# A change to a kernel

A Trainium2 kernel in Tile for eight cores. Each change is traced through the code before it is run; then its result is given, and at the end why.

## The inputs

From the reference program:

~~~python
kernel_name = 'mk_adj_resnorm_d1_adj_r2_fb550d'
_drawn_inputs = setup_float32
def setup_float32(seed: int=0):
    np.random.seed(seed)
    _w = jnp.asarray
    def _rec_inputs():
        import jax
        import jax.numpy as jnp
        _gk = jax.random.key(0)
        x = 7.22e-05 + 1 * jax.random.normal(jax.random.fold_in(_gk, 1), (2048, 512), jnp.float32)
        _w = (1.0 + jnp.arange(2048, dtype=jnp.float32)) ** (-0.5)
        _w = _w / _w.mean()
        _pij = jnp.clip(0.000976562 * _w[:, None] * _w[None, :], 0.0, 1.0)
        _a = jax.random.uniform(jax.random.fold_in(_gk, 2), (2048, 2048)) < _pij
        _a = jnp.logical_or(_a, jnp.swapaxes(_a, -1, -2))
        _a = jnp.logical_or(_a, jnp.eye(2048, dtype=bool))
        _af = _a.astype(jnp.float32)
        _d = jnp.maximum(_af.sum(-1), 1.0) ** (-0.5)
        _af = _af * _d[..., :, None] * _d[..., None, :]
        adj = _af
        return (x, adj)
    x, adj = _rec_inputs()
    def _L0_gnn_setup():
        import jax, jax.numpy as jnp
        import numpy as np
        N = 4096
        D = 512
        def adjacent_mat(adj):
            adj = adj + jnp.eye(adj.shape[0], dtype=adj.dtype)
            deg = jnp.sum(adj, axis=1)
            dinv = jnp.where(deg > 0, deg ** (-0.5), 0.0).astype(adj.dtype)
            return dinv[:, None] * adj * dinv[None, :]
        key = jax.random.key(0)
        k1, k2 = jax.random.split(key)
        x = jax.random.normal(k1, (N, D), dtype=jnp.float32)
        Coefficient2 = 1e-08 * jnp.ones((N, N), dtype=jnp.float32)
        A = jax.random.uniform(k2, (N, N), dtype=jnp.float32)
        return {'x': x, 'Coefficient2': Coefficient2, 'A': A}
    _L0_gnn_all = _L0_gnn_setup()
    _L0_gnn_in = {k: v for k, v in _L0_gnn_all.items() if k in ()}
    del _L0_gnn_all
    return {'x': x, 'adj': adj}
def setup_float32(seed=0):
    import zlib
    import numpy as np
    out = dict(_drawn_inputs(seed))
    spreads = {}
    factors = {}
    for name, (base, spread) in spreads.items():
        noise = np.random.default_rng([zlib.crc32(name.encode()), seed]).standard_normal(out[name].shape)
        drawn = base * np.exp(spread * noise) if base else spread * noise
        out[name] = jnp.asarray(drawn.astype(out[name].dtype))
    for name, factor in factors.items():
        out[name] = (out[name] * factor).astype(out[name].dtype)
    return out
def setup_inputs():
    return {k: jnp.asarray(v).astype(jnp.bfloat16) for k, v in setup_float32(0).items()}
~~~

## The kernel

This version passes the check below.

~~~python
import concourse.bass as bass
import concourse.tile as tile
from concourse import libnrt, mybir
from concourse.masks import make_identity
BF = mybir.dt.bfloat16
F32 = mybir.dt.float32
ALU = mybir.AluOpType
ACTF = mybir.ActivationFunctionType
AX = mybir.AxisListType
ET = mybir.EngineType
N, D, R, P, M = 2048, 512, 256, 128, 2
H = D // 2
G = [list(range(8))]
SYNC = mybir.DependencyInfo(mybir.DependencyClass.Sync, mybir.DependencyReason.DATA)
def input_shard_spec():
    return {"adj": (("core_a", "core_b", "hbm"), None)}
def kernel(tc, ins, outs):
    nc = tc.nc
    x, adj, out = ins["x"], ins["adj"], outs[0]
    with (
        tc.sbuf_pool(name="sbuf", bufs=1) as sb,
        tc.psum_pool(name="pst", bufs=4) as pst,
        tc.psum_pool(name="ps", bufs=1) as ps,
    ):
        T = lambda shape, dt, name: sb.tile(shape, dt, name=name)
        xp = [[T([P, 8, H], BF, f"x{h}{m}") for m in range(M)] for h in range(2)]
        ar = [T([P, N], BF, f"ar{m}") for m in range(M)]
        ac = [T([P, 8, R], BF, f"ac{m}") for m in range(M)]
        at = [T([P, 8, R], BF, f"at{m}") for m in range(M)]
        s = [T([P, 8, R], BF, f"s{m}") for m in range(M)]
        sd = [[T([P, R], BF, f"sd{m}{r}") for r in range(8)] for m in range(M)]
        NP = 26
        part = T([P, NP], F32, "part")
        pall = T([P, 8, NP], F32, "pall")
        w = [[T([P, H], BF, f"w{m}{h}") for h in range(2)] for m in range(M)]
        wall = [[T([P, 8, H], BF, f"wall{m}{h}") for h in range(2)] for m in range(M)]
        oa = T([P, D], BF, "oa")
        oalla = T([P, 8, D], BF, "oalla")
        ob = T([P, D], BF, "ob")
        oallb = T([P, 8, D], BF, "oallb")
        xv = x[:, :].rearrange("(r m p) d -> m p r d", p=P, m=M)
        shared = [pall[:]] + [a[:] for a in ac] + [wall[m][h][:] for m in range(M) for h in range(2)]
        shared += [oalla[:]] + [oallb[:]]
        with (
            tc.collective(replica_groups=G, shared_outs=shared, sems=15) as cc,
            tc.manual_schedule(engines={ET.PE, ET.DVE, ET.Activation, ET.SP, ET.Pool}),
        ):
            def gather(dst, src, i):
                inc = cc.remote_dma_broadcast_einops(dst, src, remote_sem=cc.sems[i], repeat="R p f -> S p R f")
                cc.wait_inc(cc.sems[i], inc, acquire=[dst])
            def swap(m):
                inc = cc.remote_dma_broadcast_einops(
                    ac[m][:],
                    ar[m][:].rearrange("p (s f) -> p s f", s=8),
                    remote_sem=cc.sems[5 + m],
                    rearrange="R p S f -> S p R f",
                )
                trig = cc.triggers[-1]
                cc.wait_inc(cc.sems[5 + m], inc, acquire=[ac[m][:]])
                return trig
            def loadx(h, m, r0, r1):
                return nc.sync.dma_start(out=xp[h][m][:, r0:r1, :], in_=xv[m][:, r0:r1, h * H : (h + 1) * H])
            def after(inst, dep):
                tc.add_manual_dep(inst.ins, dep.ins.name, SYNC, reason="order of the DMA queue")
            PIECES = [(0, 0, 1024), (0, 1024, 2048), (1, 0, 1024), (1, 1024, 1536), (1, 1536, 2048)]
            for m, c0, c1 in PIECES:
                nc.sync.dma_start(out=ar[m][:, c0:c1], in_=adj[m * P : (m + 1) * P, c0:c1])
            dz = T([P, 512], BF, "dz")
            nc.vector.memset(dz[:], 0.0)
            ones = T([P, 1], BF, "ones")
            nc.vector.memset(ones[:], 1.0)
            eps = T([P, 1], F32, "eps")
            nc.vector.memset(eps[:], 1e-5)
            warm = T([P, 1], F32, "warm")
            nc.scalar.activation(warm[:], eps[:], ACTF.Sqrt)
            ident = T([P, P], BF, "ident")
            make_identity(nc, ident[:])
            z = [[None, None], [None, None]]
            z[0] = [ps.tile([P, 512], F32, name=f"z0{m}", tag=f"z0{m}") for m in range(M)]
            dps = ps.tile([P, 512], F32, name="dps", tag="dps")
            def dummy(n, cols=512):
                for _ in range(n):
                    nc.tensor.matmul(dps[:, 0:cols], dz[:, 0:P], dz[:, 0:cols], start=True, stop=True)
            cp = ps.tile([P, M, 16], F32, name="cp", tag="cp")
            junk = T([P, 1024], BF, "junk")
            pts = [[pst.tile([P, 4, R], BF, name="pt", tag="pt") for hf in range(2)] for m in range(M)]
            def colsum(m, k0, k1):
                for k in range(k0, k1):
                    nc.tensor.matmul(
                        cp[:, m, k : k + 1], ar[m][:, k * P : (k + 1) * P], ones[:], start=True, stop=True
                    )
            def transp(m, k0, k1, par):
                for k in range(k0, k1):
                    if k % 2 in par:
                        nc.tensor.transpose(
                            pts[k % 2][k // 8][:, k // 2 % 4, m * P : (m + 1) * P],
                            ar[m][:, k * P : (k + 1) * P],
                            ident[:],
                        )
            def rowsum(m, c0, mid, c1, j):
                i = min(j, 1)
                if c1 > mid:
                    nc.scalar.activation(
                        junk[:, 0 : c1 - mid], ar[m][:, mid:c1], ACTF.Copy, accum_out=part[:, 19 + 5 * m + i : 20 + 5 * m + i]
                    )
                half = (mid - c0) // 2
                jv = T([P, half], F32, f"jv{m}{j}")
                return nc.vector.scalar_tensor_tensor(
                    jv[:],
                    ar[m][:, c0 : c0 + half],
                    0.0,
                    ar[m][:, c0 + half : mid],
                    ALU.add,
                    ALU.add,
                    accum_out=part[:, 16 + 5 * m + j : 17 + 5 * m + j],
                )
            nc.vector.memset(part[:], 0.0)
            pid_a = nc.scalar.partition_id()
            pid_p = nc.gpsimd.partition_id()
            colsum(0, 0, 8)
            transp(0, 0, 8, (0, 1))
            rowsum(0, 0, 512, 1024, 0)
            colsum(0, 8, 16)
            transp(0, 8, 16, (0, 1))
            rowsum(0, 1024, 1536, 2048, 1)
            g0 = nc.vector.tensor_copy(part[:, 0:16], cp[:, 0, :])
            colsum(1, 0, 8)
            rowsum(1, 0, 640, 1024, 0)
            colsum(1, 8, 12)
            g1 = rowsum(1, 1024, 1536, 1536, 1)
            colsum(1, 12, 16)
            rowsum(1, 1536, 1920, 2048, 2)
            nc.vector.tensor_tensor(part[:, 0:16], part[:, 0:16], cp[:, 1, :], ALU.add)
            transp(1, 0, 16, (0,))
            transp(1, 0, 16, (1,))
            swap(0)
            gather(pall[:], part[:], 0)
            after(loadx(0, 0, 0, 2), g0)
            after(loadx(0, 0, 2, 8), g1)
            dummy(2)
            cpd = ps.tile([P, 512], F32, name="cpd", tag="cp")
            nc.tensor.matmul(cpd[:], dz[:, 0:P], dz[:], start=True, stop=True)
            def add(m, r0, r1):
                q = slice(r0, r1)
                a = pts[m][0][:, q, :] if r1 <= 4 else at[m][:, q, :]
                eng = nc.gpsimd if (m, r0) in ((0, 6), (1, 4)) else nc.vector
                return eng.tensor_tensor(s[m][:, q, :], a, ac[m][:, q, :], ALU.add)
            def copy_at(m, r0, r1):
                nc.scalar.copy(at[m][:, r0:r1, :], pts[m][r0 // 4][:, r0 % 4 : r0 % 4 + r1 - r0, :])
            ga = add(0, 0, 4)
            after(swap(1), ga)
            for q in [(0, 1, 0, 2), (0, 1, 2, 5), (0, 1, 5, 8), (1, 0, 0, 4), (1, 0, 4, 8), (1, 1, 0, 4), (1, 1, 4, 8)]:
                l = loadx(*q)
                if q == (0, 1, 0, 2):
                    after(l, ga)
            copy_at(0, 4, 8)
            add(0, 6, 8)
            csum = T([P, 16], F32, "csum")
            rsum = T([P, 8, M], F32, "rsum")
            deg = T([P, 16], F32, "deg")
            msk = T([P, 16], mybir.dt.uint32, "msk")
            sq = T([P, 16], F32, "sq")
            dinv = T([P, 8, M], F32, "dinv")
            nc.vector.memset(dinv[:], 0.0)
            nc.vector.reduce_sum(csum[:], pall[:, :, 0:16].rearrange("p r k -> p k r"), AX.X)
            nc.vector.reduce_sum(rsum[:], pall[:, :, 16:26].rearrange("p r (m c) -> p r m c", m=M), AX.X)
            nc.vector.scalar_tensor_tensor(
                deg[:], csum[:], 2.0, rsum[:].rearrange("p r m -> p (r m)"), ALU.add, ALU.add
            )
            nc.scalar.activation(sq[:], deg[:], ACTF.Sqrt)
            nc.vector.tensor_single_scalar(msk[:], deg[:], 0.0, ALU.is_gt)
            add(0, 4, 5)
            nc.vector.reciprocal(sq[:], sq[:])
            nc.vector.copy_predicated(dinv[:].rearrange("p r m -> p (r m)"), msk[:], sq[:])
            copy_at(1, 4, 8)
            dmy = T([P, M], F32, "dmy")
            c2 = T([P, M], F32, "c2")
            V, A = nc.vector, nc.scalar
            nc.gpsimd.tensor_copy(dmy[:], dinv[:, bass.ds(pid_p, 1), :].rearrange("p o m -> p (o m)"))
            nc.gpsimd.tensor_tensor(c2[:], dmy[:], dmy[:], ALU.mult)
            nc.gpsimd.tensor_scalar_mul(c2[:], c2[:], 2.0)
            add(1, 4, 6)
            v = [[T([P, H], F32, f"v{m}{h}") for h in range(2)] for m in range(M)]
            def own(m, h):
                nc.gpsimd.tensor_scalar_mul(
                    v[m][h][:], xp[h][m][:, bass.ds(pid_p, 1), :].rearrange("p o f -> p (o f)"), c2[:, m : m + 1]
                )
            def scale(eng, m, r):
                d = dinv[:, r, m : m + 1]
                if eng is nc.scalar:
                    nc.scalar.mul(sd[m][r][:], s[m][:, r, :], d)
                else:
                    nc.vector.tensor_scalar_mul(sd[m][r][:], s[m][:, r, :], d)
            scale(V, 0, 0)
            scale(V, 0, 1)
            scale(A, 0, 2)
            scale(V, 0, 3)
            scale(A, 0, 4)
            add(0, 5, 6)
            scale(V, 0, 5)
            scale(A, 0, 6)
            add(1, 0, 2)
            scale(V, 0, 7)
            scale(V, 1, 0)
            scale(A, 1, 1)
            add(1, 2, 4)
            scale(V, 1, 2)
            scale(A, 1, 3)
            scale(V, 1, 4)
            scale(A, 1, 5)
            add(1, 6, 8)
            scale(V, 1, 6)
            scale(A, 1, 7)
            copy_at(0, 0, 4)
            copy_at(1, 0, 4)
            own(0, 0)
            own(1, 0)
            def mm1(z, m, h, mm, r0):
                for r in range(r0, r0 + 4):
                    nc.tensor.matmul(
                        z[:, 0:H],
                        sd[mm][r][:, m * P : (m + 1) * P],
                        xp[h][mm][:, r, :],
                        start=(mm == 0 and r == 0),
                        stop=(mm == 1 and r == 7),
                    )
            def evac(z, m, h):
                nc.vector.scalar_tensor_tensor(
                    w[m][h][:], z[:, 0:H], dmy[:, m : m + 1], v[m][h][:], ALU.mult, ALU.add
                )
                gather(wall[m][h][:], w[m][h][:], 1 + 2 * h + m)
            for mm in range(M):
                for r in range(8):
                    for m in range(M):
                        nc.tensor.matmul(
                            z[0][m][:, 0:H],
                            sd[mm][r][:, m * P : (m + 1) * P],
                            xp[0][mm][:, r, :],
                            start=(mm == 0 and r == 0),
                            stop=(mm == 1 and r == 7),
                        )
            for m in range(M):
                evac(z[0][m], m, 0)
            for m in range(M):
                own(m, 1)
            z[1] = [pst.tile([P, 512], F32, name=f"z1{m}", tag="pt") for m in range(M)]
            for m, i in ((0, 0), (1, 0), (0, 1), (1, 1), (0, 2), (0, 3), (1, 2), (1, 3)):
                mm1(z[1][m], m, 1, i // 2, i % 2 * 4)
                if i == 3:
                    evac(z[1][m], m, 1)
            xown = lambda h, m: xp[h][m][:, bass.ds(pid_a, 1), :].rearrange("p o f -> p (o f)")
            ya = [dps[:, 0:H], cpd[:, 0:H]]
            yb = [ps.tile([P, H], F32, name=f"yb{b}", tag=f"z0{b}") for b in range(2)]
            KS = [(mm, r) for mm in range(M) for r in range(8)]
            def finish(st, tag, meanwhile=lambda mv: None):
                mv = T([P, 2], F32, f"mv{tag}")
                sd_ = T([P, 1], F32, f"std{tag}")
                rs = T([P, 1], F32, f"rs{tag}")
                nc.vector.bn_aggr(mv[:], st[:])
                nc.scalar.activation(sd_[:], mv[:, 1:2], ACTF.Sqrt, bias=eps[:])
                meanwhile(mv)
                nc.vector.reciprocal(rs[:], sd_[:])
                return mv, rs
            for h in range(2):
                nc.scalar.copy(ya[h], xown(h, 0))
            for b in range(2):
                for h in range(2):
                    nc.scalar.copy(yb[b][h * 64 : h * 64 + 64, :], xown(h, 1)[b * 64 : b * 64 + 64, :])
            def tile_b(b, ks):
                for i in ks:
                    mm, r = KS[i]
                    for h in range(2):
                        nc.tensor.matmul(
                            yb[b][h * 64 : h * 64 + 64, :],
                            at[mm][:, r, P + b * 64 : P + b * 64 + 64],
                            wall[mm][h][:, r, :],
                            start=False,
                            stop=(i == 15),
                            skip_group_check=True,
                            tile_position=(0, 64 * h),
                        )
            EARLY = 1
            sta = T([P, 2, 6], F32, "sta")
            for h in range(2):
                for i, (mm, r) in enumerate(KS):
                    if (h, i) == (1, 8):
                        tile_b(0, range(EARLY))
                    nc.tensor.matmul(
                        ya[h],
                        at[mm][:, r, 0:P],
                        wall[mm][h][:, r, :],
                        start=False,
                        stop=(i == 15),
                        skip_group_check=True,
                    )
                nc.vector.bn_stats(sta[:, h, :], ya[h])
            yca = T([P, H], F32, "yca")
            mv, rs = finish(
                sta, "a", lambda mv: nc.vector.tensor_scalar(yca[:], ya[0], mv[:, 0:1], None, ALU.subtract)
            )
            nc.scalar.mul(oa[:, 0:H], yca[:], rs[:])
            nc.vector.tensor_scalar(oa[:, H:D], ya[1], mv[:, 0:1], rs[:], ALU.subtract, ALU.mult)
            nc.scalar.dma_start(out=out[0:P, :], in_=oa[:])
            for b in range(2):
                c = b * 64
                tile_b(b, range(0 if b else EARLY, 16))
                stb = T([P, 2, 6], F32, f"stb{b}")
                nc.vector.bn_stats(stb[:, 0, :], yb[b][:])
                nc.vector.tensor_copy(stb[0:64, 1, :], stb[64:128, 0, :])
                nc.vector.tensor_copy(stb[64:128, 1, :], stb[0:64, 0, :])
                yc = T([P, H], F32, f"yc{b}")
                mv, rs = finish(
                    stb,
                    f"b{b}",
                    lambda mv: nc.vector.tensor_scalar(
                        yc[64:128, :], yb[b][64:128, :], mv[64:128, 0:1], None, ALU.subtract
                    ),
                )
                nc.scalar.mul(ob[c : c + 64, H:D], yc[64:128, :], rs[64:128, :])
                nc.vector.tensor_scalar(
                    ob[c : c + 64, 0:H], yb[b][0:64, :], mv[0:64, 0:1], rs[0:64, :], ALU.subtract, ALU.mult
                )
            ov = out[:, :].rearrange("(r q) d -> q r d", r=8)
            steps = []
            for h in range(2):
                q = slice(h * H, (h + 1) * H)
                steps.append((ov[0:P, :, q], oalla[:, :, q], oa[:, q]))
            for b in range(2):
                q = slice(b * 64, b * 64 + 64)
                steps.append((ov[P + b * 64 : P + b * 64 + 64], oallb[q], ob[q]))
            for arm in tc.SwitchCoreId([ET.Pool, ET.SP]):
                base = arm.logical - arm.logical % 8
                ph = lambda r: libnrt.logical_to_physical_core_id(base + r, arm.node_id_4)
                mask = lambda r: libnrt.get_dma_mask_from_physical(ph(r), ph(0))
                near = [r for r in range(1, 8) if bin(mask(r)).count("1") == 16]
                far = [r for r in range(1, 8) if r not in near]
                dst = libnrt.PhysicalAddress.from_phys(ph(0), arm.node_id_4)
                r = arm.logical - base
                for i, (_, every, own) in enumerate(steps if r else []):
                    cc.remote_dma(
                        every[:, r, :],
                        own,
                        remote_sem=cc.sems[7 + 2 * i + (r in far)],
                        pid=dst.pnc,
                        routing_id=dst.rid,
                        dma_engine_mask=mask(r),
                    )
                if r == 0:
                    for i, (view, every, own) in enumerate(steps):
                        if i == 3:
                            nc.sync.dma_start(out=out[P:R, :], in_=ob[:])
                        for g, grp in enumerate((near, far)):
                            total = sum(bin(mask(r)).count("1") for r in grp)
                            cc.wait_inc(cc.sems[7 + 2 * i + g], total, acquire=[every[:, r, :] for r in grp])
                            todo = list(grp)
                            while todo:
                                r0 = r1 = todo.pop(0)
                                while todo and todo[0] == r1 + 1:
                                    r1 = todo.pop(0)
                                nc.sync.dma_start(out=view[:, r0 : r1 + 1, :], in_=every[:, r0 : r1 + 1, :])
~~~

## The check

Each version is built for the chip and then run in the instruction-level simulator with its race detector on. The run must end, and the outputs must be finite and agree with the reference within bounds. A version can fail by a data race, a semaphore race, a deadlock, NaN or inf, wrong values, a read of memory that it has not written, or a refusal by the build. The simulator fills memory that was never written with NaN and refuses most reads of bytes that still belong to an earlier tile. Tile gives a tile its slot at its first write; tiles of one tag take their slots in the order in which the code first writes them, while other ready work may be reordered; a deadlock over slots is found when the kernel is built.

## Change 1, to the kernel above

~~~diff
--- before.py
+++ after.py
@@ -42,7 +42,7 @@
         shared = [pall[:]] + [a[:] for a in ac] + [wall[m][h][:] for m in range(M) for h in range(2)]
         shared += [oalla[:]] + [oallb[:]]
         with (
-            tc.collective(replica_groups=G, shared_outs=shared, sems=15) as cc,
+            tc.collective(replica_groups=G, shared_outs=shared, sems=12) as cc,
             tc.manual_schedule(engines={ET.PE, ET.DVE, ET.Activation, ET.SP, ET.Pool}),
         ):
             def gather(dst, src, i):
@@ -135,8 +135,8 @@
             transp(1, 0, 16, (1,))
             swap(0)
             gather(pall[:], part[:], 0)
-            after(loadx(0, 0, 0, 2), g0)
-            after(loadx(0, 0, 2, 8), g1)
+            after(loadx(0, 0, 0, 3), g0)
+            after(loadx(0, 0, 3, 8), g1)
             dummy(2)
             cpd = ps.tile([P, 512], F32, name="cpd", tag="cp")
             nc.tensor.matmul(cpd[:], dz[:, 0:P], dz[:], start=True, stop=True)
@@ -197,13 +197,13 @@
             scale(V, 0, 3)
             scale(A, 0, 4)
             add(0, 5, 6)
+            scale(V, 0, 7)
             scale(V, 0, 5)
             scale(A, 0, 6)
             add(1, 0, 2)
-            scale(V, 0, 7)
+            add(1, 2, 4)
             scale(V, 1, 0)
             scale(A, 1, 1)
-            add(1, 2, 4)
             scale(V, 1, 2)
             scale(A, 1, 3)
             scale(V, 1, 4)
@@ -321,6 +321,7 @@
                     ob[c : c + 64, 0:H], yb[b][0:64, :], mv[0:64, 0:1], rs[0:64, :], ALU.subtract, ALU.mult
                 )
             ov = out[:, :].rearrange("(r q) d -> q r d", r=8)
+            SEM = [7, 8, 9, 10, 11, 0, 5, 6]
             steps = []
             for h in range(2):
                 q = slice(h * H, (h + 1) * H)
@@ -340,7 +341,7 @@
                     cc.remote_dma(
                         every[:, r, :],
                         own,
-                        remote_sem=cc.sems[7 + 2 * i + (r in far)],
+                        remote_sem=cc.sems[SEM[2 * i + (r in far)]],
                         pid=dst.pnc,
                         routing_id=dst.rid,
                         dma_engine_mask=mask(r),
@@ -351,7 +352,7 @@
                             nc.sync.dma_start(out=out[P:R, :], in_=ob[:])
                         for g, grp in enumerate((near, far)):
                             total = sum(bin(mask(r)).count("1") for r in grp)
-                            cc.wait_inc(cc.sems[7 + 2 * i + g], total, acquire=[every[:, r, :] for r in grp])
+                            cc.wait_inc(cc.sems[SEM[2 * i + g]], total, acquire=[every[:, r, :] for r in grp])
                             todo = list(grp)
                             while todo:
                                 r0 = r1 = todo.pop(0)
~~~

### Trace

1. The diff, in order.
 - `sems=15` becomes `sems=12`: the collective semaphore list shrinks.
 - The two `loadx(0, 0, ...)` calls split at r=3 instead of r=2: `xp[0][0]` and the SP DMA queue.
 - The scale/add block: `scale(V, 0, 7)` moves ahead of `scale(V, 0, 5)`, and `add(1, 2, 4)` moves ahead of `scale(V, 1, 0)`; this touches DVE order, `s`, `sd`, `ac[1]` and `pts[1][0]`.
 - `SEM = [7, 8, 9, 10, 11, 0, 5, 6]` is new.
 - `remote_dma` and the final `wait_inc` index `cc.sems` through `SEM`.

2. Index range. Gathers use `sems[0]` (pall) and `1 + 2*h + m`, which is 1 to 4. Swaps use 5 and 6. The final steps index `SEM[2*i + g]`: i=0 gives 7, 8; i=1 gives 9, 10; i=2 gives 11, 0; i=3 gives 5, 6. The largest index into `SEM` is 7 of eight entries, and the largest semaphore is 11 of 12. Sender and waiter use the same expression, with `r in far` matching g=1. No index is out of range.

3. Load split. `loadx(0, 0, 0, 3)` writes r 0..2 and `loadx(0, 0, 3, 8)` writes r 3..7, so all eight rows of `xp[0][0]` are covered once, before `mm1`-style matmuls and `own(0, 0)` read them. The waits on `g0` and `g1` are on DVE instructions issued earlier, neither of which needs x. That place is sound.

4. Does `scale(V, 0, 7)` read `s[0][:, 7]` before it is written? The writer is `add(0, 6, 8)`, which goes to gpsimd because (0, 6) is in the tuple, and is printed before `csum`. Its inputs are `at[0]` from `copy_at(0, 4, 8)` and `ac[0]`. On Pool it precedes the `dmy` copy, so it does not wait for `dinv`. DVE waiting for it therefore waits on work that needs nothing from later DVE instructions. `scale(V, 0, 5)` still follows `add(0, 5, 6)`. No cycle, and the cross-engine semaphore is Tile's to generate.

5. Does the earlier `add(1, 2, 4)` stall or form a cycle? It reads `pts[1][0][:, 2:4]` and `ac[1]`. `add(1, 0, 2)`, directly before it, already needs `ac[1]`, delivered by `swap(1)`, which waits only for `ga`. Its result feeds `scale(V, 1, 2)` and `scale(A, 1, 3)`, both later. ACT's next item `scale(A, 1, 1)` needs only `add(1, 0, 2)`. Inputs are one PSUM and one SBUF tensor, within VectorE's limit of one PSUM tensor input. The slots for `z[1]` under tag `pt` are taken much later, after `copy_at`. DVE order stays acyclic.

6. Reuse of semaphore 0: can a far core's `ob` increment reach core 0 while core 0 still waits for `pall`? Sender r issues step i=2 after writing `ob[0:64]`, which reads `yb[0]`, which needs every row of `wall[mm][h]`, row 0 included. Core 0's row comes from `evac`, which reads `dmy` and z; those rest on `dinv`, on `csum`, and so on core 0's acquire of `pall`. Thus core 0's first wait has been met, with all eight contributions, before any sender can raise semaphore 0 again.

7. Semaphores 5 and 6, same question. Core 0's `w` reads z over all 16 `sd[mm][r]`. These read all of `s[0]` and `s[1]`, so every add of `ac[0]` and `ac[1]`, on DVE and on Pool, has completed before core 0 broadcasts `w`. Step i=3 on the senders follows all of `wall`. The old waits are passed before the new increments on 5 and 6.

8. Is the second wait satisfied by stale counts? Only core 0 waits in its arm, with `total` on a semaphore that already received the gather or swap amount. The call names an increment (`inc`, `total`), which suggests accumulation over the earlier one. The implementation of `wait_inc` is not printed, and this file waits twice on no semaphore before the change. Near and far of one step remain on separate semaphores, and no two final groups share one.

9. Weighing. The load and reorder hunks close on their producers. The riskiest new access is the increment of `sems[0]`, 5 and 6 by the final sends; the dependence through `gather(wall[m][h][:], w[m][h][:], 1 + 2 * h + m)` orders it behind the old waits. The remaining doubt is the unseen count kept by `wait_inc`; failing that, a semaphore race would be first. The forecast is a pass.

Verdict before the run: it passes the check (chance of passing: 75 in 100).

### Result

The version passed the check.

## Why change 1 passed

A near version failed with a semaphore race:

~~~text
concourse.bass_interp.WorkerRaceCondition: Worker process crashed during simulation: 1 (exit code 1)
Worker 1 raised bass_rust.SemaphoreRace: core 1 (I-595) increments semaphore 103:collective_2_88 from 16 to 32 and is ordered neither after PE (I-3677)'s wait for it >= 16 nor after core 0 (I-370) (incremented it to 2), core 2 (I-370) (incremented it to 4), core 1 (I-370) (incremented it to 6), core 6 (I-370) (incremented it to 8), core 5 (I-370) (incremented it to 10), core 7 (I-370) (incremented it to 12), core 4 (I-370) (incremented it to 14), core 3 (I-370) (incremented it to 16), which that wait counted: on hardware it may land first and be what that wait saw instead.
~~~

From that version to this one:

~~~diff
--- before.py
+++ after.py
@@ -43,5 +43,5 @@
         shared += [oalla[:]] + [oallb[:]]
         with (
-            tc.collective(replica_groups=G, shared_outs=shared, sems=8) as cc,
+            tc.collective(replica_groups=G, shared_outs=shared, sems=12) as cc,
             tc.manual_schedule(engines={ET.PE, ET.DVE, ET.Activation, ET.SP, ET.Pool}),
         ):
@@ -322,5 +322,5 @@
                 )
             ov = out[:, :].rearrange("(r q) d -> q r d", r=8)
-            SEM = [0, 1, 2, 3, 4, 5, 6, 7]
+            SEM = [7, 8, 9, 10, 11, 0, 5, 6]
             steps = []
             for h in range(2):
~~~

The easiest place to break was the reuse of semaphores already counted up by gathers and swaps. `SEM` reuses only 0, 5 and 6. Core 0's waits on those guard `pall` and `ac[0]`, `ac[1]`. The degree sums read `pall`, the adds read `ac`, and both lead through `dinv`, `s`, `sd` and `z` into `w`. Core 0 then sends `w` with `gather(wall[m][h][:], w[m][h][:], 1 + 2 * h + m)`. Every sender's `tile_b` reads row 0 of each `wall`, so its final sends on 0, 5 and 6 come after core 0's old waits.

The near version's `SEM = [0, 1, 2, 3, 4, 5, 6, 7]` gave final sends semaphores 1 to 4, the `wall` gathers' own. Core 1 needs core 0's `w` to finish `oa`, but not core 0's PE having waited for `wall`. Nor does it need the peers' `wall` rows to have landed on core 0. The message shows both: core 1's increment from 16 to 32 is ordered neither after PE's wait for 16 nor after the eight increments which that wait counted. The wait is PE's because `wait_inc` itself holds no engine: the later readers of the buffer in `acquire=` wait, and only PE reads `wall`. An increment of 16 with a PE wait fits a near send; the name `collective_2_88` makes slot 2 likely, `wall[1][0]` against the second half of `oa`.

The rule comes from the message: a later increment must be ordered after the earlier wait it could meet, or after the increments which that wait counted. No run here was on a chip.

The trace in hindsight. Steps 6 and 7 decided it: they followed the dependence from core 0's old waits through `w` and `wall` to each sender.

Step 5 has two slips that do not matter. It says `swap(1)` "waits only for `ga`"; the broadcast also reads `ar[1]`, filled by three loads in `PIECES`. It says `scale(A, 1, 1)` "needs only `add(1, 0, 2)`"; it also reads `dinv[:, 1, 1:2]`, written earlier by `copy_predicated`.

Step 8 left `wait_inc` open because its body is not printed. It only declares that the semaphore will gain a further count, and the near run's step from 16 to 32 shows that the semaphore is not reset in between. Step 8 is also loose in saying that core 0 "waits in its arm" on a semaphore that already received an amount: the declaration holds no engine, the later reads of `every` wait, and of the eight semaphores in `SEM` only 0, 5 and 6 had been counted up before. The pass settles that doubt for the simulator.

To carry over. When a collective semaphore is reused, trace whether every later remote increment depends on data the waiting core sent after its earlier wait was met, or is otherwise ordered after that wait or after the increments which it counted. Here a wait guarding input to `w` qualified, and one guarding `wall` itself did not.
